# A change to a kernel

A Trainium2 kernel in raw Bass. Each change is traced through the code before it is run; then its result is given, and at the end why.

## The inputs

From the reference program:

~~~python
kernel_name = 'mk_macaron_d1_jaxref_r8_4f45bb'
~~~

The reference program's inputs, by name, type and shape:

~~~text
L0_attn_x: float32 [8, 1024, 128]
L0_attn_time_decay: float32 [128]
L0_attn_time_first: float32 [128]
L0_attn_time_mix_k: float32 [1, 1, 128]
L0_attn_time_mix_v: float32 [1, 1, 128]
L0_attn_time_mix_r: float32 [1, 1, 128]
L0_attn_Wk: float32 [128, 128]
L0_attn_Wv: float32 [128, 128]
L0_attn_Wr: float32 [128, 128]
L0_attn_Wo: float32 [128, 128]
L0_ffn_Wq: float32 [128, 512]
L0_ffn_Wkv: float32 [128, 1024]
L0_ffn_Ws: float32 [128, 8]
L0_ffn_Wo: float32 [8, 64, 128]
L0_ffn_bo: float32 [8, 128]
~~~

## The kernel

This version passes the check below. Parts that the changes do not touch are left out, as marked.

~~~python
from contextlib import ExitStack
import concourse.bass as bass
from concourse import mybir
F32 = mybir.dt.float32
F32R = mybir.dt.float32r
BF16 = mybir.dt.bfloat16
I32 = mybir.dt.int32
U32 = mybir.dt.uint32
ALU = mybir.AluOpType
ACT = mybir.ActivationFunctionType
AX = mybir.AxisListType
P = 128
NB, T, C = 8, 1024, 128
NT = T // P
H, DH, TOPK = 8, 64, 3
NS = (TOPK * T + H * (P - 1)) // P
SLOTS = NS * P
EPS = 1e-5
NEG_INF = -1e38
SCALE = DH ** -0.5
GATE_CHAIN, WKV_CHAIN = 46, 7
WORK = 6336
AHEAD, SCORED, BEHIND = 3, 2, 2
STATS_STEP, LN_STEP, TURN_STEP, LOGIT_STEP, RANK_STEP, KEY_STEP = 4, 8, 8, 9, 15, NS - SCORED
VALUE_TILES = {-3: (0, 1, 2), -2: (3, 4, 5), -1: (6, 7)}
class Chain:
    def __init__(self, eng, sem, start, passed=None):
        self.eng, self.sem, self.start, self.passed, self.n = eng, sem, start, passed, 0
    def done(self, ins):
        self.n += 1
        ins.then_inc(self.sem, 1)
    def wait(self):
        self.eng.wait_ge(self.sem, self.start + self.n)
        if self.passed is not None:
            self.eng.sem_inc(self.passed, 1)
    def link(self, ins):
        self.done(ins)
        self.wait()
class Tile:
    def __init__(self, t, least, half):
        self.t, self.least, self.par, self.same = t, least, least % 2, half
    def live(self):
        return 0 <= self.least < NS
class Step:
    def __init__(self, s, i=None):
        self.s, self.i = s, i
    def tile(self, c):
        t = self.s + c
        if self.i is None:
            return Tile(t, t, t // 2)
        return Tile(self.i * 2 + t, t, self.i + t // 2)
def pipeline(eng, step, between):
    s = -AHEAD
    for stop, looped in ((10, 0), (14, 1), (16, 0), (26, 1), (NS + BEHIND, 0)):
        if looped:
            with eng.Fori(0, (stop - s) // 2) as i:
                for par in range(2):
                    step(Step(s + par, i))
            s = stop
        while s < stop:
            between(s)
            step(Step(s))
            s += 1
def build(nc, x_in, time_decay, time_first, mix_k, mix_v, mix_r, rk_w, rv_w, rr_w, ro_w,
          q_w, kv_w, s_w, o_w, o_b, out):
    ctx = ExitStack()
    with ctx:
        def sb(name, shape, dt=F32):
            return ctx.enter_context(nc.sbuf_tensor(name, shape, dt))
        def sem(name):
            return ctx.enter_context(nc.semaphore(name))
        x_slots = nc.dram_tensor("x_slots", (2 * SLOTS, C), F32, kind="Internal").ap()
        y_slots = nc.dram_tensor("y_slots", (2 * SLOTS, C), F32, kind="Internal").ap()
        x = sb("x", [P, NB * T])
        with ExitStack() as early:
            def lent(name, n):
                return early.enter_context(nc.sbuf_tensor(name, [P, n], F32))
# ... lines 78 to 85 left out
        V = sb("V", [P, H, NT, 2, DH], F32R)
        xn = sb("xn", [P, NT * C])
# ... lines 88 to 93 left out
        GT = sb("GT", [P, H, C])
        wv = sb("wv", [P, H * DH])
        wo = sb("wo", [P, H * C])
        bias = sb("bias", [NT * H, T])
        gT = sb("gT", [NT * H, P])
# ... lines 99 to 110 left out
        stats = sb("stats", [P, NT, 6])
        mv = sb("mv", [P, NT, 2])
        rstd = sb("rstd", [P, 2, NT])
# ... lines 114 to 129 left out
        at = 0
        def take(*shape):
            nonlocal at
            n = 1
            for d in shape:
                n *= d
            names = "abc"[:len(shape)]
            v = work[:, at:at + n]
            at += n
            if len(shape) > 1:
                v = v.rearrange(f"p ({' '.join(names)}) -> p {' '.join(names)}", **dict(zip(names, shape)))
            return v
# ... lines 142 to 148 left out
        y_sb = take(2, C)
        assert at <= work.shape[1], at
        at = 0
        wq_raw, wk_raw = take(512), take(512)
        wqT, wkT = take(H, C)[0:DH], take(H, C)[0:DH]
        zeros = take(C)
        rw_raw = take(4, C)
        ones_f, ones_h, iota_f = take(P), take(H, H), take(32 * H // 4 * 4)
        iota_i = iota_f.bitcast(I32)
        assert at <= work.shape[1]
        S = ctx.enter_context(nc.psum_tensor("S", [P, 2, T], F32))
        TP = ctx.enter_context(nc.psum_tensor("TP", [P, T], F32))
        OB = ctx.enter_context(nc.psum_tensor("OB", [P, 512], F32))
        MB = ctx.enter_context(nc.psum_tensor("MB", [P, 512], F32))
        xT_ps, y_ps, gT_ps = MB[:, 0:128], MB[:, 128:256], MB[0:NT * H, 256:384]
        logit_ps, rank_ps, count_ps = MB[:, 384:448], MB[:, 384:448], MB[:, 448:456]
        o_ps = OB[:, 0:2 * P]
        loaded, x_loaded, zeroed, consts, pool_setup = sem("loaded"), sem("x_loaded"), sem("zeroed"), sem("consts"), sem("pool_setup")
        w_turned, w_copied = sem("w_turned"), sem("w_copied")
        g_made, g_copied = sem("g_made"), sem("g_copied")
        cols_made, bias_made = sem("cols_made"), sem("bias_made")
        stats_made, mv_made, rstd_made, xn_made = sem("stats_made"), sem("mv_made"), sem("rstd_made"), sem("xn_made")
        xn_turned, xT_made = sem("xn_turned"), sem("xT_made")
        logits_made, eg_made, eg1_made, sg_made = sem("logits_made"), sem("eg_made"), sem("eg1_made"), sem("sg_made")
        mask_made, rank_made, rank_copied = sem("mask_made"), sem("rank_made"), sem("rank_copied")
        slots_made, scattered = sem("slots_made"), sem("scattered")
        a_made, a_hi_made, a_lo_made = sem("a_made"), sem("a_hi_made"), sem("a_lo_made")
        v_made, v_hi_made, v_lo_made = sem("v_made"), sem("v_hi_made"), sem("v_lo_made")
        xs_loaded = [sem(f"xs_loaded{i}") for i in range(2)]
        xs_turned, xs_hi_made, xs_lo_made = sem("xs_turned"), sem("xs_hi_made"), sem("xs_lo_made")
        s_made, max_made, p_made = sem("s_made"), sem("max_made"), sem("p_made")
        p_turned, pT_hi_made, pT_lo_made = sem("p_turned"), sem("pT_hi_made"), sem("pT_lo_made")
        v_now_made, o_made, rden_made, oT_made = sem("v_now_made"), sem("o_made"), sem("rden_made"), sem("oT_made")
        oT_half, y_made, y_copied = sem("oT_half"), sem("y_made"), sem("y_copied")
        dense_made, gT_turned, gT_made, b_made, b_added = (sem("dense_made"), sem("gT_turned"), sem("gT_made"),
                                                           sem("b_made"), sem("b_added"))
        y_stored = [sem(f"y_stored{i}") for i in range(2)]
        y_gathered, ffn_done = [sem(f"y_gathered{j}") for j in range(TOPK)], sem("ffn_done")
# ... lines 187 to 194 left out
        passed = sem("passed")
        NCONST = 13
        NLOAD = 1 + 6 + 4 + 5
        NDMA = TOPK * NT * 16
        COMBINE = 8
        block = ctx.enter_context(nc.Block())
        V_all = V[:, :, :, :, :].rearrange("p h n a d -> p (h n a d)")
        def head_on(eng, b, t):
            return nc.values_load(head_of[0:1, bass.ds((b % 2) * 32 + t, 1)], engines=[eng.engine], min_val=0, max_val=H - 1,
                                  skip_runtime_bounds_check_because="it counts the heads that start no later than the "
                                  "tile, less one: head 0 always does, and there are H")
        def key_heads(s):
            return range(2 * (s - KEY_STEP), 2 * (s - KEY_STEP) + 2)
        def runs(eng, layer, run):
            with eng.Fori(0, NB - 1) as b:
                run(b, b + layer * NB, True)
            run(NB - 1, NB - 1 + layer * NB, False)
        @block.sync
        def _(sp):
            def load_x(b, sem):
                sp.dma_start(x[:, b * T:(b + 1) * T].rearrange("p (n c) -> p n c", c=C),
                             x_in[b].rearrange("(n p) c -> p n c", p=P)).then_inc(sem, 16)
# ... lines 217 to 225 left out
            for n in range(NT):
                sp.dma_start(bias[n * H:(n + 1) * H, n * C:(n + 1) * C], o_b).then_inc(bias_made, 16)
            for i, w in enumerate((rk_w, rv_w, rr_w, ro_w)):
                sp.dma_start(rw_raw[:, i, :], w).then_inc(loaded, 16)
# ... lines 230 to 234 left out
            for half in (x_slots[0:SLOTS], x_slots[SLOTS:2 * SLOTS], y_slots[SLOTS:2 * SLOTS]):
                sp.dma_start(half.rearrange("(n p) c -> p n c", p=P),
                             zeros.unsqueeze(1).broadcast_to([P, NS, C])).then_inc(zeroed, 16)
            for b in range(1, NB):
                load_x(b, x_loaded)
            def load(b, f, a):
                first = (b % 2) * SLOTS
                sp.dma_start(xs[:, a.par, :], x_slots[bass.ds(first + a.t * P, P), :]).then_inc(xs_loaded[a.par], 16)
            def load_first_two(b, f):
                sp.wait_ge(scattered, (f + 1) * NDMA)
                for t in range(2):
                    load(b, f, Tile(t, t, 0))
            def run(b, f, more):
                def step(st):
                    a = st.tile(AHEAD + 1)
                    if a.least >= 2 and a.live():
                        sp.wait_ge(xs_turned, f * NS + a.t - 1)
                        load(b, f, a)
                    if more and st.s == NS:
                        sp.wait_ge(xs_turned, f * NS + NS)
                        load_first_two(b + 1, f + 1)
                    y = st.tile(-BEHIND)
                    if y.live():
                        sp.wait_ge(y_copied, f * NS + y.t + 1)
                        sp.dma_start(y_slots[bass.ds((b % 2) * SLOTS + y.t * P, P), :], y_sb[:, y.par, :]).then_inc(y_stored[y.par], 16)
                pipeline(sp, step, lambda s: None)
            for layer in range(2):
# ... lines 262 to 265 left out
        def _(pool):
# ... lines 267 to 285 left out
            def root(r):
                pool.wait_ge(mv_made, r + 1)
                pool.sem_inc(passed, 1)
                pool.tensor_scalar(rstd[:, 0, :], mv[:, :, 1], EPS, None, ALU.add).then_inc(pow_chain, 1)
                pool.wait_ge(pow_chain, r + 1)
                pool.tensor_tensor(rstd[:, 1, :], rstd[:, 0, :], powr[:, :], ALU.pow).then_inc(rstd_made, 1)
            def gates(b, f, first=False):
                ch = Chain(pool, gate_chain, f * GATE_CHAIN, passed)
                low = lower[:, :, :].unsqueeze(1).broadcast_to([P, NT, H, H])
                def total(src, tmp, dst):
                    ch.link(pool.tensor_tensor(tmp[..., 0:4], src[..., 0:4], src[..., 4:8], ALU.add))
                    ch.link(pool.tensor_tensor(tmp[..., 0:2], tmp[..., 0:2], tmp[..., 2:4], ALU.add))
                    ch.link(pool.tensor_tensor(dst, tmp[..., 0:1], tmp[..., 1:2], ALU.add))
                def by_head(i):
                    return small[:, i, :].rearrange("p (n h) -> p n h", h=H)
# ... lines 301 to 318 left out
                ch.link(pool.tensor_scalar(half, sg, 0.5, None, ALU.mult))
                pool.tensor_tensor(dense_w, mask, half, ALU.mult).then_inc(dense_made, 1)
                pool.tensor_copy(mask_b[:, :, :], mask).then_inc(mask_made, 1)
                ch.link(pool.tensor_tensor(c1, mask.unsqueeze(2).broadcast_to([P, NT, H, H]), low, ALU.mult))
# ... lines 323 to 356 left out
                total(pick, tmp, slot_f[:, :, :].unsqueeze(3))
                pool.tensor_scalar(slot_next[:, :, :], slot_f[:, :, :], flip[:, 0:1], None, ALU.add).then_inc(slots_made, 1)
                pool.wait_ge(slots_made, f + 1)
                pool.sem_inc(passed, 1)
# ... lines 361 to 363 left out
                for j in range(TOPK):
                    for n in range(NT):
                        pool.indirect_dma_start(
                            out=x_slots, out_offset=bass.IndirectOffsetOnAxis(ap=slot_next[:, j, n:n + 1], axis=0),
                            in_=xn[:, n * C:(n + 1) * C], in_offset=None).then_inc(scattered, 16)
                ch.link(pool.tensor_tensor(pick, sel, half.unsqueeze(1).broadcast_to(each), ALU.mult))
                total(pick, tmp, gate_next[:, :, :].unsqueeze(3))
                assert ch.n == GATE_CHAIN, ch.n
            def turn_over(f):
                ch = Chain(pool, add_chain, f * COMBINE)
                ch.done(pool.tensor_copy(slot_now[:, :, :], slot_next[:, :, :]))
                ch.link(pool.tensor_copy(gate_now[:, :, :], gate_next[:, :, :]))
            def gather(f, j):
                for n in range(NT):
                    pool.indirect_dma_start(
                        out=y_got[:, j % 2, n * C:(n + 1) * C], out_offset=None, in_=y_slots,
                        in_offset=bass.IndirectOffsetOnAxis(ap=slot_now[:, j, n:n + 1], axis=0)).then_inc(y_gathered[j], 16)
            def gather_two(f):
                pool.wait_ge(y_stored[0], (f + 1) * (16 * 16))
                pool.wait_ge(y_stored[1], (f + 1) * (15 * 16))
                pool.sem_inc(passed, 1)
                gather(f, 0)
                gather(f, 1)
            def combine(b, f):
                xb = x[:, bass.ds(b * T, T)]
                ch = Chain(pool, add_chain, f * COMBINE + 2, passed)
                pool.wait_ge(b_added, f + 1)
                for j in range(TOPK):
                    y = y_got[:, j % 2, :].rearrange("p (n c) -> p n c", c=C)
                    pool.wait_ge(y_gathered[j], (f + 1) * (NT * 16))
                    g = gate_now[:, j, :].unsqueeze(2).broadcast_to([P, NT, C])
                    ch.link(pool.tensor_tensor(y, y, g, ALU.mult))
                    ch.link(pool.tensor_tensor(xb, xb, y_got[:, j % 2, :], ALU.add))
                    if j + 2 < TOPK:
                        pool.sem_inc(passed, 1)
                        gather(f, j + 2)
                assert ch.n == COMBINE - 2
                pool.sem_inc(ffn_done, 1)
            def ffn(layer):
                f0 = layer * NB
                if layer == 0:
                    root(0)
                gates(0, f0, layer == 0)
                turn_over(f0)
                def run(b, f, more):
                    if more:
                        root(f + (layer * NB + 1))
                        gates(b + 1, f + 1)
                    elif layer == 0:
                        return
                    gather_two(f)
                    combine(b, f)
                    if layer == 1:
                        xb = x[:, bass.ds(b * T, T)]
                        pool.dma_start(out[bass.ds(b, 1)].rearrange("o (n p) c -> p (o n) c", p=P),
                                       xb.rearrange("p (n c) -> p n c", c=C)).then_inc(stored, 16)
                    if more:
                        turn_over(f + 1)
                runs(pool, layer, run)
            pool.wait_ge(g_copied, 1)
            ffn(0)
            def time_mix(b):
                root(b + (NB + 1))
                pool.wait_ge(p_scanned, b + 1)
                pool.tensor_tensor(new_w[:, :], k[:, :], pp[:, 1:1 + T], ALU.subtract).then_inc(arg_made_p, 1)
                pool.wait_ge(p_out_made, b + 1)
                pool.tensor_tensor(old_u[:, :], pp[:, 0:T], p_out[:, :], ALU.subtract).then_inc(arg_made_p, 1)
                pool.wait_ge(exp_made, b * 4 + 2)
                pool.tensor_tensor(kv_w_new[:, :], new_w[:, :], v[:, :], ALU.mult).then_inc(kv_made, 1)
                pool.wait_ge(exp_made, b * 4 + 4)
                pool.tensor_tensor(kv_u_new[:, :], new_u[:, :], v[:, :], ALU.mult).then_inc(kv_made, 1)
            root(NB)
            gather_two(NB - 1)
# ... lines 437 to 443 left out
        def _(act):
            act.wait_ge(w_turned, 1)
            act.activation(wqT.rearrange("p h c -> p (h c)"), S[0:DH, 0, :], ACT.Copy).then_inc(w_copied, 1)
            act.activation(wkT.rearrange("p h c -> p (h c)"), S[0:DH, 1, :], ACT.Copy).then_inc(w_copied, 1)
            act.activation(rw_T[:, :, :].rearrange("p a b -> p (a b)"), TP[:, 0:512], ACT.Copy).then_inc(w_copied, 1)
            act.wait_ge(g_made, 1)
            act.activation(GT[:, :, :].rearrange("p h c -> p (h c)"), S[:, 0, :], ACT.Copy, scale=SCALE).then_inc(g_copied, 1)
            act.wait_ge(loaded, 16 * NLOAD)
            act.activation(cols[:, 5:6], cols[:, 0:1], ACT.Exp).then_inc(cols_made, 1)
            def transpose_out(r):
                act.wait_ge(xn_turned, r + 1)
                act.activation(xT[:, 1:1 + T], TP[:, :], ACT.Copy).then_inc(xT_made, 1)
            def gate_exp(f):
                act.wait_ge(logits_made, f + 1)
                act.activation(eg, logit_ps, ACT.Exp, scale=-1.0).then_inc(eg_made, 1)
            def rank_copy(f):
                act.wait_ge(rank_made, f + 1)
                act.activation(ranks_sb[:, :], MB[:, 384:456], ACT.Copy).then_inc(rank_copied, 1)
            def keys(f, heads):
                for h in heads:
                    act.wait_ge(a_made, f * H + (h + 1))
                    act.activation(A_hi[:, h * T:(h + 1) * T], S[:, h % 2, :], ACT.Copy).then_inc(a_hi_made, 1)
            def values(f, tiles):
                for n in tiles:
                    act.wait_ge(v_made, f * NT + (n + 1))
                    act.activation(V[:, :, n, 0, :], TP[:, (n % 2) * 512:(n % 2) * 512 + 512].rearrange("p (h d) -> p h d", h=H),
                                   ACT.Copy).then_inc(v_hi_made, 1)
            def weights_turned_out(f):
                act.wait_ge(gT_turned, f + 1)
                act.activation(gT[:, :], gT_ps, ACT.Copy).then_inc(gT_made, 1)
            def run(layer, b, f, more):
                act.wait_ge(slots_made, f + 1)
                act.sem_inc(passed, 1)
                def step(st):
                    a, e, p, y = (st.tile(c) for c in (AHEAD, 1, 0, -BEHIND))
                    if more and st.s > KEY_STEP:
                        keys(f + 1, key_heads(st.s - 1))
                    if p.live():
                        for i in range(2):
                            act.wait_ge(p_turned, (f * NS + p.t) * 2 + (i + 1))
                            if p.least >= 2:
                                act.wait_ge(o_made, f * NS + p.t - 1)
                            act.activation(pT_hi[:, p.par, i * 512:(i + 1) * 512], TP[:, i * 512:(i + 1) * 512],
                                           ACT.Copy).then_inc(pT_hi_made, 1)
                    if e.live():
                        act.wait_ge(max_made, f * NS + e.t + 1)
                        if e.least >= 2:
                            act.wait_ge(p_turned, (f * NS + e.t) * 2 - 2)
                        act.activation(probs[:, e.par, :], S[:, e.par, :], ACT.Exp, bias=mx[:, e.par:e.par + 1],
                                       accum_out=den[:, bass.ds(e.t, 1)]).then_inc(p_made, 1)
                    if y.live():
                        act.wait_ge(y_made, f * NS + y.t + 1)
                        act.wait_ge(rden_made, f * NS + y.t + 1)
                        if a.live():
                            act.wait_ge(xs_turned, f * NS + a.t + 1)
                        if more and st.s == LOGIT_STEP:
                            gate_exp(f + 1)
                        if more and st.s == RANK_STEP:
                            rank_copy(f + 1)
                            weights_turned_out(f + 1)
                        if y.least >= 2:
                            act.wait_ge(y_stored[y.par], (f * (16 - y.par) + y.same) * 16)
                        act.activation(y_sb[:, y.par, :], y_ps, ACT.Copy, scale=rden[:, y.par:y.par + 1]).then_inc(y_copied, 1)
                    if a.live():
                        act.wait_ge(xs_turned, f * NS + a.t + 1)
                        if a.least >= 2:
                            act.wait_ge(s_made, f * NS + a.t - 1)
                        act.activation(xs_hi[:, a.par, :], xT_ps, ACT.Copy).then_inc(xs_hi_made, 1)
                    if p.live():
                        in_V = act.snap(head_on(act, b, p.t) * (NT * 2 * DH))
                        act.activation(V_now[:, p.par, :], V_all[:, bass.ds(in_V, NT * 2 * DH)].bitcast(F32),
                                       ACT.Copy).then_inc(v_now_made, 1)
                    if more and st.s == TURN_STEP:
                        transpose_out(f + (layer * NB + 1))
                    if st.s in VALUE_TILES:
                        values(f, VALUE_TILES[st.s])
                pipeline(act, step, lambda s: None)
                if more:
                    keys(f + 1, key_heads(NS + BEHIND - 1))
            def ffn(layer):
                f0 = layer * NB
                if layer == 0:
                    transpose_out(0)
                    gate_exp(0)
                rank_copy(f0)
                weights_turned_out(f0)
                keys(f0, range(H))
                runs(act, layer, lambda b, f, more: run(layer, b, f, more))
            ffn(0)
            def front(b):
                act.wait_ge(xn_turned, b + (NB + 1))
                act.activation(xT[:, 1:1 + 512], OB[:, :], ACT.Copy)
                act.activation(xT[:, 513:1 + T], MB[:, :], ACT.Copy).then_inc(xT_made, 1)
            def copy_kvr(b, first):
                act.wait_ge(kvr_made, b * 3 + 1)
                act.activation(k[:, :], S[:, 0, :], ACT.Copy).then_inc(kvr_copied, 1)
                act.wait_ge(kvr_made, b * 3 + 2)
                if not first:
                    act.wait_ge(kv_made, b * 2)
                act.activation(v[:, :], S[:, 1, :], ACT.Copy).then_inc(kvr_copied, 1)
                act.wait_ge(kvr_made, b * 3 + 3)
                if not first:
                    act.wait_ge(div_made, b + 0)
                act.activation(e_r[:, :], TP[:, :], ACT.Exp, scale=-1.0).then_inc(kvr_copied, 1)
            def time_mix(b, more):
                for to, made, n in ((old_w, arg_made, 1), (new_w, arg_made_p, 1), (new_u, arg_made, 2), (old_u, arg_made_p, 2)):
                    act.wait_ge(made, b * 2 + n)
                    act.activation(to[:, :], to[:, :], ACT.Exp).then_inc(exp_made, 1)
                front(b + 1)
                if more:
                    copy_kvr(b + 1, False)
                else:
                    gate_exp(NB)
# ... lines 557 to 563 left out
        def _(dve):
            dve.memset(bias[:, :], 0.0).then_inc(bias_made, 1)
            dve.wait_ge(cols_made, 1)
            dve.wait_ge(consts, NCONST)
            dve.tensor_scalar(cols[:, 5:6], cols[:, 5:6], -1.0, None, ALU.mult).then_inc(cols_made, 1)
            dve.wait_ge(cols_made, 2)
            def norm_stats(b, r):
                for n in range(NT):
                    ins = dve.bn_stats(stats[:, n, :], x[:, bass.ds(b * T + n * C, C)])
                ins.then_inc(stats_made, 1)
                dve.wait_ge(stats_made, r + 1)
                dve.sem_inc(passed, 1)
                for n in range(NT):
                    ins = dve.bn_aggr(mv[:, n, :], stats[:, n, :])
                ins.then_inc(mv_made, 1)
            def norm_apply(b, r):
                dve.wait_ge(rstd_made, r + 1)
                for n in range(NT):
                    ins = dve.tensor_scalar(xn[:, n * C:(n + 1) * C], x[:, bass.ds(b * T + n * C, C)],
                                            mv[:, n, 0:1], rstd[:, 1, n:n + 1], ALU.subtract, ALU.mult)
                ins.then_inc(xn_made, 1)
            def gate_scores(f):
                dve.wait_ge(eg_made, f + 1)
                dve.tensor_scalar(eg, eg, 1.0, None, ALU.add).then_inc(eg1_made, 1)
                dve.wait_ge(eg1_made, f + 1)
                dve.reciprocal(sg.rearrange("p n h -> p (n h)"), eg).then_inc(sg_made, 1)
            def keys(f, heads):
                for h in heads:
                    dve.wait_ge(a_hi_made, f * H + (h + 1))
                    dve.tensor_tensor(A_lo[:, h * T:(h + 1) * T], S[:, h % 2, :],
                                      A_hi[:, h * T:(h + 1) * T].bitcast(F32), ALU.subtract).then_inc(a_lo_made, 1)
            def values(f, tiles):
                for n in tiles:
                    dve.wait_ge(v_hi_made, f * NT + (n + 1))
                    dve.tensor_tensor(V[:, :, n, 1, :], TP[:, (n % 2) * 512:(n % 2) * 512 + 512].rearrange("p (h d) -> p h d", h=H),
                                      V[:, :, n, 0, :].bitcast(F32), ALU.subtract).then_inc(v_lo_made, 1)
            def add_bias(b, f):
                dve.wait_ge(b_made, f + 1)
                xb = x[:, bass.ds(b * T, T)]
                dve.tensor_tensor(xb, TP[:, :], xb, ALU.add).then_inc(b_added, 1)
            def run(layer, b, f, more):
                def step(st):
                    o = st.tile(-BEHIND)
                    if o.live():
                        dve.wait_ge(p_made, f * NS + o.t + 1)
                        if o.least >= 2:
                            dve.wait_ge(y_copied, f * NS + o.t - 1)
                        dve.reciprocal(rden[:, o.par:o.par + 1], den[:, bass.ds(o.t, 1)]).then_inc(rden_made, 1)
                        dve.wait_ge(o_made, f * NS + o.t + 1)
                        dve.tensor_copy(oT[:, o.par, :], o_ps[:, 0:P]).then_inc(oT_half, 1)
                        dve.wait_ge(oT_half, f * NS + o.t + 1)
                        dve.tensor_tensor(oT[:, o.par, :], o_ps[:, P:2 * P], oT[:, o.par, :], ALU.add).then_inc(oT_made, 1)
                    if more and st.s > KEY_STEP:
                        keys(f + 1, key_heads(st.s - 1))
                    p = st.tile(0)
                    if p.live():
                        for i in range(2):
                            part = slice(i * 512, (i + 1) * 512)
                            dve.wait_ge(pT_hi_made, (f * NS + p.t) * 2 + (i + 1))
                            dve.tensor_tensor(pT_lo[:, p.par, part], TP[:, part], pT_hi[:, p.par, part].bitcast(F32),
                                              ALU.subtract).then_inc(pT_lo_made, 1)
                    m = st.tile(SCORED)
                    if m.live():
                        dve.wait_ge(s_made, f * NS + m.t + 1)
                        dve.tensor_reduce(mx[:, m.par:m.par + 1], S[:, m.par, :], AX.X, ALU.max, negate=True).then_inc(max_made, 1)
                    a = st.tile(AHEAD)
                    if a.live():
                        dve.wait_ge(xs_hi_made, f * NS + a.t + 1)
                        dve.tensor_tensor(xs_lo[:, a.par, :], xT_ps, xs_hi[:, a.par, :].bitcast(F32),
                                          ALU.subtract).then_inc(xs_lo_made, 1)
                    if more and st.s == LOGIT_STEP:
                        gate_scores(f + 1)
                    if more and st.s == RANK_STEP:
                        add_bias(b + 1, f + 1)
                    if st.s in VALUE_TILES:
                        values(f, VALUE_TILES[st.s])
                def between(s):
                    if more and s == STATS_STEP:
                        norm_stats(b + 1, f + (layer * NB + 1))
                    if more and s == LN_STEP:
                        dve.wait_ge(scattered, (f + 1) * NDMA)
                        norm_apply(b + 1, f + (layer * NB + 1))
                pipeline(dve, step, between)
                if more:
                    keys(f + 1, key_heads(NS + BEHIND - 1))
            def ffn(layer):
                if layer == 0:
                    norm_stats(0, 0)
                    norm_apply(0, 0)
                    gate_scores(0)
                add_bias(0, layer * NB)
                keys(layer * NB, range(H))
                dve.wait_ge(x_loaded, 16 * (NB - 1))
                runs(dve, layer, lambda b, f, more: run(layer, b, f, more))
            def mix_weights():
                for i in range(3):
                    now, last = w_now[:, i * C:(i + 1) * C], w_last[:, i * C:(i + 1) * C]
                    dve.tensor_scalar(now, rw_T[:, i, :], cols[:, 2 + i:3 + i], None, ALU.mult).then_inc(mix_made, 1)
                    dve.wait_ge(mix_made, 2 * i + 1)
                    dve.tensor_tensor(last, rw_T[:, i, :], now, ALU.subtract).then_inc(mix_made, 1)
                dve.memset(pp[:, 0:1], NEG_INF).then_inc(mix_made, 1)
                dve.memset(aa[:, 0:1], 0.0).then_inc(mix_made, 1)
                dve.memset(bb[:, 0:1], 0.0).then_inc(mix_made, 1)
                dve.wait_ge(mix_made, 9)
            def add_out(b):
                dve.wait_ge(ro_made, b + 1)
                for i, bank in enumerate((OB, MB)):
                    xb = x[:, bass.ds(b * T + i * 512, 512)]
                    ins = dve.tensor_tensor(xb, bank[:, :], xb, ALU.add)
                ins.then_inc(wkv_done, 1)
            def time_mix(b, first, more):
# ... lines 675 to 679 left out
                dve.wait_ge(kvr_copied, b * 3 + 1)
                dve.tensor_tensor_scan(p_new, w.broadcast_to([P, T]), k[:, :], NEG_INF, ALU.add, ALU.max).then_inc(p_scanned, 1)
                dve.wait_ge(p_scanned, b + 1)
                dve.scalar_tensor_tensor(out=old_w[:, :], in0=p_old, scalar=w, in1=p_new,
                                         op0=ALU.add, op1=ALU.subtract).then_inc(arg_made, 1)
                dve.scalar_tensor_tensor(out=p_out[:, :], in0=k[:, :], scalar=u, in1=p_old,
                                         op0=ALU.add, op1=ALU.max).then_inc(p_out_made, 1)
                dve.wait_ge(p_out_made, b + 1)
                dve.scalar_tensor_tensor(out=new_u[:, :], in0=k[:, :], scalar=u, in1=p_out[:, :],
                                         op0=ALU.add, op1=ALU.subtract).then_inc(arg_made, 1)
                if not first:
                    add_out(b - 1)
# ... lines 692 to 694 left out
                dve.wait_ge(kv_made, b * 2 + 1)
                ch.link(dve.tensor_tensor_scan(aa[:, 1:1 + T], old_w[:, :], kv_w_new[:, :], 0.0, ALU.mult, ALU.add))
                dve.wait_ge(exp_made, b * 4 + 4)
                ch.link(dve.tensor_tensor(bb[:, 0:T], old_u[:, :], bb[:, 0:T], ALU.mult))
                ch.done(dve.tensor_tensor(aa[:, 0:T], old_u[:, :], aa[:, 0:T], ALU.mult))
                ch.link(dve.tensor_tensor(den_u[:, :], bb[:, 0:T], new_u[:, :], ALU.add))
                dve.wait_ge(kvr_copied, b * 3 + 3)
                dve.scalar_tensor_tensor(out=p_out[:, :], in0=e_r[:, :], scalar=1.0, in1=den_u[:, :],
                                         op0=ALU.add, op1=ALU.mult).then_inc(div_made, 1)
                dve.wait_ge(kv_made, b * 2 + 2)
                ch.done(dve.tensor_tensor(kv_u_new[:, :], aa[:, 0:T], kv_u_new[:, :], ALU.add))
                dve.wait_ge(div_made, b + 1)
                if not more:
                    gate_scores(NB)
                ch.link(dve.reciprocal(p_out[:, :], p_out[:, :]))
                assert ch.n == WKV_CHAIN, ch.n
                dve.tensor_tensor(rw[:, :], kv_u_new[:, :], p_out[:, :], ALU.mult).then_inc(rw_made, 1)
            dve.wait_ge(cols_made, 2)
            dve.wait_ge(loaded, 16 * NLOAD)
            dve.wait_ge(g_copied, 1)
            ffn(0)
            dve.wait_ge(ffn_done, NB - 1)
            mix_weights()
            norm_stats(0, NB)
            norm_apply(0, NB)
            time_mix(0, True, True)
            dve.wait_ge(ffn_done, NB)
            with dve.Fori(1, NB - 1) as b:
                time_mix(b, False, True)
            time_mix(NB - 1, False, False)
            add_out(NB - 1)
            ffn(1)
        @block.tensor
        def _(pe):
# ... lines 729 to 739 left out
            ins.then_inc(g_made, 1)
            pe.wait_ge(g_copied, 1)
            pe.wait_ge(bias_made, 1 + NT * 16)
            def turn(r):
                pe.wait_ge(xn_made, r + 1)
                for n in range(NT):
                    ins = pe.transpose(TP[:, n * P:(n + 1) * P], xn[:, n * C:(n + 1) * C], ident[:, :])
                ins.then_inc(xn_turned, 1)
            def xT_tile(n):
                return xT[:, 1 + n * P:1 + (n + 1) * P]
            def logits(f):
                for n in range(NT):
                    ins = pe.matmul(logit_ps[:, n * H:(n + 1) * H], xT_tile(n), ws[:, :], start=True, stop=True)
                ins.then_inc(logits_made, 1)
            def ranks(f):
                pe.wait_ge(dense_made, f + 1)
                pe.sem_inc(passed, 1)
                pe.transpose(gT_ps, dense[:, :], ident[:, :]).then_inc(gT_turned, 1)
                pe.wait_ge(mask_made, f + 1)
                m = mask_b[:, :, :].rearrange("p n h -> p (n h)")
                pe.matmul(rank_ps, tri[:, :], m, start=True, stop=False, skip_group_check=True)
                for d in range(1, NT):
                    pe.matmul(rank_ps[:, d * H:NT * H], ones[:, :], m[:, 0:(NT - d) * H], start=False,
                              stop=(d == NT - 1), skip_group_check=True)
                for n in range(NT):
                    ins = pe.matmul(count_ps, ones[:, :], mask_b[:, n, :], start=(n == 0), stop=(n == NT - 1))
                ins.then_inc(rank_made, 1)
            def biases(f):
                pe.wait_ge(gT_made, f + 1)
                for i in range(2):
                    ins = pe.matmul(TP[:, i * 512:(i + 1) * 512], gT[:, :], bias[:, i * 512:(i + 1) * 512], start=True, stop=True)
                ins.then_inc(b_made, 1)
            def keys(f, heads):
                for h in heads:
                    if h >= 2:
                        pe.wait_ge(a_lo_made, f * H + (h - 1))
                    for i in range(2):
                        ins = pe.matmul(S[:, h % 2, i * 512:(i + 1) * 512], GT[:, h, :],
                                        xT[:, 1 + i * 512:1 + (i + 1) * 512], start=True, stop=True)
                    ins.then_inc(a_made, 1)
            def values(f, tiles):
                for n in tiles:
                    if n >= 2:
                        pe.wait_ge(v_lo_made, f * NT + (n - 1))
                    pe.matmul(TP[:, (n % 2) * 512:(n % 2) * 512 + 512], xT_tile(n), wv[:, :],
                              start=True, stop=True).then_inc(v_made, 1)
            def run(layer, b, f, more):
                r = f + (layer * NB + 1)
                pe.wait_ge(slots_made, f + 1)
                pe.sem_inc(passed, 1)
                def step(st):
                    a, q, p, o, y = (st.tile(c) for c in (AHEAD, SCORED, 0, -1, -BEHIND))
                    if p.live():
                        pe.wait_ge(p_made, f * NS + p.t + 1)
                        if more and st.s == TURN_STEP + 1:
                            pe.wait_ge(xT_made, r + 1)
                        if more and st.s == RANK_STEP + 1:
                            pe.wait_ge(b_added, f + 2)
                        for i in range(2):
                            if p.least >= 1:
                                pe.wait_ge(pT_lo_made, (f * NS + p.t) * 2 + (i - 1))
                            else:
                                pe.wait_ge(v_lo_made, (f + 1) * NT)
                            for n in range(4 * i, 4 * i + 4):
                                ins = pe.transpose(TP[:, n * P:(n + 1) * P], probs[:, p.par, n * P:(n + 1) * P], ident[:, :])
                            ins.then_inc(p_turned, 1)
                    if q.live():
                        in_A = pe.snap(head_on(pe, b, q.t) * T)
                    if q.live():
# ... lines 809 to 813 left out
                        for n, (xx, A) in enumerate(((xs_hi, A_hi), (xs_lo, A_hi), (xs_hi, A_lo))):
                            for i in range(2):
                                ins = pe.matmul(S[:, q.par, i * 512:(i + 1) * 512], xx[:, q.par, :],
                                                A[:, bass.ds(in_A + i * 512, 512)], start=(n == 0), stop=(n == 2))
                        ins.then_inc(s_made, 1)
                    if y.live():
                        in_wo = pe.snap(head_on(pe, b, y.t) * C)
                    if y.live():
                        pe.wait_ge(oT_made, f * NS + y.t + 1)
                        if y.least >= 1:
                            pe.wait_ge(y_copied, f * NS + y.t)
                    if a.least >= 1 and a.least <= NS:
                        pe.wait_ge(xs_lo_made, f * NS + a.t)
                    if more and st.s == LOGIT_STEP:
                        logits(f + 1)
                    if more and st.s == RANK_STEP:
                        ranks(f + 1)
                    if y.live():
                        pe.matmul(y_ps, oT[:, y.par, :], wo[:, bass.ds(in_wo, C)], start=True, stop=True).then_inc(y_made, 1)
                    if a.live():
                        pe.wait_ge(xs_loaded[a.par], (f * (16 - a.par) + a.same + 1) * 16)
                        pe.transpose(xT_ps, xs[:, a.par, :], ident[:, :]).then_inc(xs_turned, 1)
                    if o.live():
                        pe.wait_ge(pT_lo_made, (f * NS + o.t) * 2 + 2)
                        pe.wait_ge(v_now_made, f * NS + o.t + 1)
                        if o.least >= 1:
                            pe.wait_ge(oT_made, f * NS + o.t)
                        for n in range(NT):
                            ins = pe.matmul(o_ps, V_now[:, o.par, n * 2 * DH:(n + 1) * 2 * DH], pT[:, o.par, :, n * P:(n + 1) * P],
                                            start=(n == 0), stop=(n == NT - 1))
                        ins.then_inc(o_made, 1)
                    if st.s in VALUE_TILES:
                        values(f, VALUE_TILES[st.s])
                    if more and st.s >= KEY_STEP:
                        pe.wait_ge(p_made, (f + 1) * NS)
                        keys(f + 1, key_heads(st.s))
                    if more and st.s == RANK_STEP:
                        pe.wait_ge(pT_lo_made, (f * NS + (RANK_STEP + 1)) * 2)
                        biases(f + 1)
                    if more and st.s == TURN_STEP:
                        pe.wait_ge(pT_lo_made, (f * NS + (TURN_STEP + 1)) * 2)
                        turn(r)
                pipeline(pe, step, lambda s: None)
                pe.wait_ge(y_copied, (f + 1) * NS)
            def ffn(layer):
                f0, r0 = layer * NB, 2 * layer * NB
                if layer == 0:
                    turn(r0)
                    pe.wait_ge(xT_made, r0 + 1)
                    logits(f0)
                    pe.wait_ge(eg_made, f0 + 1)
                ranks(f0)
                pe.wait_ge(rank_copied, f0 + 1)
                biases(f0)
                pe.wait_ge(b_added, f0 + 1)
                keys(f0, range(H))
                runs(pe, layer, lambda b, f, more: run(layer, b, f, more))
            ffn(0)
            def turn_apart(b):
                pe.wait_ge(xn_made, b + (NB + 1))
                for n in range(NT):
                    bank = (OB, MB)[n // 4]
                    ins = pe.transpose(bank[:, (n % 4) * P:(n % 4 + 1) * P], xn[:, n * C:(n + 1) * C], ident[:, :])
                ins.then_inc(xn_turned, 1)
                pe.wait_ge(xT_made, b + (NB + 1))
            def front(b, first):
                turn_apart(b)
                for i, dst in enumerate((S[:, 0, :], S[:, 1, :], TP[:, :])):
                    if not first:
                        pe.wait_ge(kvr_copied, b * 3 + (i - 2))
                    for c in range(2):
                        pe.matmul(dst[:, c * 512:(c + 1) * 512], w_now[:, i * C:(i + 1) * C],
                                  xT[:, 1 + c * 512:1 + (c + 1) * 512], start=True, stop=False)
                        ins = pe.matmul(dst[:, c * 512:(c + 1) * 512], w_last[:, i * C:(i + 1) * C],
                                        xT[:, c * 512:(c + 1) * 512], start=False, stop=True)
                    ins.then_inc(kvr_made, 1)
            def out_rows(b):
                pe.wait_ge(rw_made, b + 1)
                for n in range(NT):
                    bank = (OB, MB)[n // 4]
                    ins = pe.matmul(bank[:, (n % 4) * C:(n % 4 + 1) * C], rw[:, n * P:(n + 1) * P], rw_T[:, 3, :],
                                    start=True, stop=True)
                ins.then_inc(ro_made, 1)
# ... lines 897 to 907 left out
_INS = ['L0_attn_x', 'L0_attn_time_decay', 'L0_attn_time_first', 'L0_attn_time_mix_k', 'L0_attn_time_mix_v',
        'L0_attn_time_mix_r', 'L0_attn_Wk', 'L0_attn_Wv', 'L0_attn_Wr', 'L0_attn_Wo', 'L0_ffn_Wq', 'L0_ffn_Wkv',
        'L0_ffn_Ws', 'L0_ffn_Wo', 'L0_ffn_bo']
_OUTS = [((8, 1024, 128), 'float32')]
def kernel(**inputs):
# ... lines 913 to 918 left out
    for name in _INS:
        a = _np.ascontiguousarray(inputs[name])
        arrays[f"in_{name}_dram"] = a
        args.append(nc.dram_tensor(f"in_{name}_dram", a.shape, _mybir.dt.from_np(a.dtype), kind="ExternalInput").ap())
    for i, (shape, dtype) in enumerate(_OUTS):
        dt = _mybir.dt.from_np(_np.dtype(dtype))
        args.append(nc.dram_tensor(f"out_{i}_dram", shape, dt, kind="ExternalOutput").ap())
# ... lines 926 to 930 left out
~~~

## The check

Each version is built for the chip and then run in the instruction-level simulator with its race detector on. The run must end, and the outputs must be finite and agree with the reference within bounds. A version can fail by a data race, a semaphore race, a deadlock, NaN or inf, wrong values, a read of memory that it has not written, or a refusal by the build. The simulator fills memory that was never written with NaN and refuses most reads of bytes that still belong to an earlier tile.

## Change 1, to the kernel above

~~~diff
--- before.py
+++ after.py
@@ -21,7 +21,7 @@
 GATE_CHAIN, WKV_CHAIN = 46, 7
 WORK = 6336
 AHEAD, SCORED, BEHIND = 3, 2, 2
-STATS_STEP, LN_STEP, TURN_STEP, LOGIT_STEP, RANK_STEP, KEY_STEP = 4, 8, 8, 9, 15, NS - SCORED
+TURN_STEP, LOGIT_STEP, RANK_STEP, BIAS_STEP, KEY_STEP = 8, 9, 15, 16, NS - SCORED
 VALUE_TILES = {-3: (0, 1, 2), -2: (3, 4, 5), -1: (6, 7)}
 class Chain:
     def __init__(self, eng, sem, start, passed=None):
@@ -51,7 +51,7 @@
         return Tile(self.i * 2 + t, t, self.i + t // 2)
 def pipeline(eng, step, between):
     s = -AHEAD
-    for stop, looped in ((10, 0), (14, 1), (16, 0), (26, 1), (NS + BEHIND, 0)):
+    for stop, looped in ((10, 0), (14, 1), (16, 0), (24, 1), (NS + BEHIND, 0)):
         if looped:
             with eng.Fori(0, (stop - s) // 2) as i:
                 for par in range(2):
@@ -160,7 +160,7 @@
         TP = ctx.enter_context(nc.psum_tensor("TP", [P, T], F32))
         OB = ctx.enter_context(nc.psum_tensor("OB", [P, 512], F32))
         MB = ctx.enter_context(nc.psum_tensor("MB", [P, 512], F32))
-        xT_ps, y_ps, gT_ps = MB[:, 0:128], MB[:, 128:256], MB[0:NT * H, 256:384]
+        xT_ps, y_ps, gT_ps, b_ps = MB[:, 0:128], MB[:, 128:256], MB[0:NT * H, 256:384], MB[:, 256:384]
         logit_ps, rank_ps, count_ps = MB[:, 384:448], MB[:, 384:448], MB[:, 448:456]
         o_ps = OB[:, 0:2 * P]
         loaded, x_loaded, zeroed, consts, pool_setup = sem("loaded"), sem("x_loaded"), sem("zeroed"), sem("consts"), sem("pool_setup")
@@ -168,7 +168,7 @@
         g_made, g_copied = sem("g_made"), sem("g_copied")
         cols_made, bias_made = sem("cols_made"), sem("bias_made")
         stats_made, mv_made, rstd_made, xn_made = sem("stats_made"), sem("mv_made"), sem("rstd_made"), sem("xn_made")
-        xn_turned, xT_made = sem("xn_turned"), sem("xT_made")
+        centred, xn_turned, xT_made = sem("centred"), sem("xn_turned"), sem("xT_made")
         logits_made, eg_made, eg1_made, sg_made = sem("logits_made"), sem("eg_made"), sem("eg1_made"), sem("sg_made")
         mask_made, rank_made, rank_copied = sem("mask_made"), sem("rank_made"), sem("rank_copied")
         slots_made, scattered = sem("slots_made"), sem("scattered")
@@ -387,7 +387,7 @@
             def combine(b, f):
                 xb = x[:, bass.ds(b * T, T)]
                 ch = Chain(pool, add_chain, f * COMBINE + 2, passed)
-                pool.wait_ge(b_added, f + 1)
+                pool.wait_ge(b_added, (f + 1) * NT)
                 for j in range(TOPK):
                     y = y_got[:, j % 2, :].rearrange("p (n c) -> p n c", c=C)
                     pool.wait_ge(y_gathered[j], (f + 1) * (NT * 16))
@@ -408,6 +408,16 @@
                 def run(b, f, more):
                     if more:
                         root(f + (layer * NB + 1))
+                        pool.wait_ge(scattered, (f + 1) * NDMA)
+                        pool.sem_inc(passed, 1)
+                        normed = xn[:, :].rearrange("p (n c) -> p n c", c=C)
+                        pool.tensor_tensor(normed, x[:, bass.ds((b + 1) * T, T)].rearrange("p (n c) -> p n c", c=C),
+                                           mv[:, :, 0:1].broadcast_to([P, NT, C]), ALU.subtract).then_inc(centred, 1)
+                        pool.wait_ge(centred, f + (1 - layer))
+                        pool.wait_ge(rstd_made, f + (layer * NB + 2))
+                        pool.sem_inc(passed, 1)
+                        pool.tensor_tensor(normed, normed, rstd[:, 1, :].unsqueeze(2).broadcast_to([P, NT, C]),
+                                           ALU.mult).then_inc(xn_made, 1)
                         gates(b + 1, f + 1)
                     elif layer == 0:
                         return
@@ -576,6 +586,18 @@
                 for n in range(NT):
                     ins = dve.bn_aggr(mv[:, n, :], stats[:, n, :])
                 ins.then_inc(mv_made, 1)
+            def norm_stats_step(b, r, s):
+                n = s + AHEAD
+                if n < NT:
+                    ins = dve.bn_stats(stats[:, n, :], x[:, bass.ds(b * T + n * C, C)])
+                    if n == NT - 1:
+                        ins.then_inc(stats_made, 1)
+                elif n == NT:
+                    dve.wait_ge(stats_made, r + 1)
+                    dve.sem_inc(passed, 1)
+                    for m in range(NT):
+                        ins = dve.bn_aggr(mv[:, m, :], stats[:, m, :])
+                    ins.then_inc(mv_made, 1)
             def norm_apply(b, r):
                 dve.wait_ge(rstd_made, r + 1)
                 for n in range(NT):
@@ -600,7 +622,7 @@
             def add_bias(b, f):
                 dve.wait_ge(b_made, f + 1)
                 xb = x[:, bass.ds(b * T, T)]
-                dve.tensor_tensor(xb, TP[:, :], xb, ALU.add).then_inc(b_added, 1)
+                dve.tensor_tensor(xb, TP[:, :], xb, ALU.add).then_inc(b_added, NT)
             def run(layer, b, f, more):
                 def step(st):
                     o = st.tile(-BEHIND)
@@ -629,20 +651,18 @@
                     a = st.tile(AHEAD)
                     if a.live():
                         dve.wait_ge(xs_hi_made, f * NS + a.t + 1)
+                        if more and BIAS_STEP <= st.s < BIAS_STEP + NT:
+                            at = (b + 1) * T + (st.tile(-BIAS_STEP).t) * C
+                            dve.tensor_tensor(x[:, bass.ds(at, C)], b_ps, x[:, bass.ds(at, C)], ALU.add).then_inc(b_added, 1)
                         dve.tensor_tensor(xs_lo[:, a.par, :], xT_ps, xs_hi[:, a.par, :].bitcast(F32),
                                           ALU.subtract).then_inc(xs_lo_made, 1)
                     if more and st.s == LOGIT_STEP:
                         gate_scores(f + 1)
-                    if more and st.s == RANK_STEP:
-                        add_bias(b + 1, f + 1)
                     if st.s in VALUE_TILES:
                         values(f, VALUE_TILES[st.s])
                 def between(s):
-                    if more and s == STATS_STEP:
-                        norm_stats(b + 1, f + (layer * NB + 1))
-                    if more and s == LN_STEP:
-                        dve.wait_ge(scattered, (f + 1) * NDMA)
-                        norm_apply(b + 1, f + (layer * NB + 1))
+                    if more:
+                        norm_stats_step(b + 1, f + (layer * NB + 1), s)
                 pipeline(dve, step, between)
                 if more:
                     keys(f + 1, key_heads(NS + BEHIND - 1))
@@ -711,7 +731,6 @@
                 dve.tensor_tensor(rw[:, :], kv_u_new[:, :], p_out[:, :], ALU.mult).then_inc(rw_made, 1)
             dve.wait_ge(cols_made, 2)
             dve.wait_ge(loaded, 16 * NLOAD)
-            dve.wait_ge(g_copied, 1)
             ffn(0)
             dve.wait_ge(ffn_done, NB - 1)
             mix_weights()
@@ -793,8 +812,6 @@
                         pe.wait_ge(p_made, f * NS + p.t + 1)
                         if more and st.s == TURN_STEP + 1:
                             pe.wait_ge(xT_made, r + 1)
-                        if more and st.s == RANK_STEP + 1:
-                            pe.wait_ge(b_added, f + 2)
                         for i in range(2):
                             if p.least >= 1:
                                 pe.wait_ge(pT_lo_made, (f * NS + p.t) * 2 + (i - 1))
@@ -828,6 +845,10 @@
                         logits(f + 1)
                     if more and st.s == RANK_STEP:
                         ranks(f + 1)
+                    if more and BIAS_STEP <= st.s < BIAS_STEP + NT:
+                        if st.s == BIAS_STEP:
+                            pe.wait_ge(gT_made, f + 2)
+                        pe.matmul(b_ps, gT[:, :], bias[:, bass.ds((st.tile(-BIAS_STEP).t) * C, C)], start=True, stop=True)
                     if y.live():
                         pe.matmul(y_ps, oT[:, y.par, :], wo[:, bass.ds(in_wo, C)], start=True, stop=True).then_inc(y_made, 1)
                     if a.live():
@@ -847,9 +868,6 @@
                     if more and st.s >= KEY_STEP:
                         pe.wait_ge(p_made, (f + 1) * NS)
                         keys(f + 1, key_heads(st.s))
-                    if more and st.s == RANK_STEP:
-                        pe.wait_ge(pT_lo_made, (f * NS + (RANK_STEP + 1)) * 2)
-                        biases(f + 1)
                     if more and st.s == TURN_STEP:
                         pe.wait_ge(pT_lo_made, (f * NS + (TURN_STEP + 1)) * 2)
                         turn(r)
@@ -865,7 +883,7 @@
                 ranks(f0)
                 pe.wait_ge(rank_copied, f0 + 1)
                 biases(f0)
-                pe.wait_ge(b_added, f0 + 1)
+                pe.wait_ge(b_added, (f0 + 1) * NT)
                 keys(f0, range(H))
                 runs(pe, layer, lambda b, f, more: run(layer, b, f, more))
             ffn(0)
~~~

### Trace

1. The diff, hunk by hunk.
 - Constants: STATS_STEP and LN_STEP go, and BIAS_STEP = 16 arrives.
 - `pipeline`: the second looped stretch is 16..24 instead of 16..26.
 - PSUM: `b_ps` names MB[:, 256:384], over `gT_ps`. A semaphore `centred` is added.
 - Pool: `combine` waits b_added at (f+1)*NT; pool now computes xn for b+1 through `centred` and incs xn_made.
 - DVE: `norm_stats_step` spreads bn_stats over steps; `add_bias` incs b_added by NT; eight per-block adds from b_ps replace the call at RANK_STEP; the norm_apply in `between` goes; the g_copied wait before ffn(0) goes.
 - PE: the b_added wait at RANK_STEP+1 goes; eight matmuls go into b_ps; `biases(f + 1)` at RANK_STEP goes with its pT_lo_made wait; the ffn wait becomes (f0+1)*NT.

2. Loop split. NS = (3072+1016)//128 = 31, so KEY_STEP is 29 and the last stop is 33. The loop from 16 to 24 runs 4 trips of two, with st.s = 16 or 17 on every trip. `BIAS_STEP <= st.s < BIAS_STEP + NT` therefore holds 8 times, and st.tile(-16).t is i*2+0 or i*2+1, which gives 0..7. Step 24 is unrolled and fails the test. Had the stop stayed at 26, ten blocks would have run; the new stop fits exactly. The repeated `if st.s == BIAS_STEP` wait is harmless, since gT_made only grows.

3. Does b_ps collide in MB? PE writes it after `pe.wait_ge(xs_lo_made, f * NS + a.t)` and the wait on y_copied, so the previous step's readers are done. ACT reads y_ps and xT_ps only after xs_turned, whose transpose is issued after the b_ps matmul; PE matmuls complete in program order. DVE reads b_ps after xs_hi_made a.t+1, which follows ACT's last MB read of the step. The next PE write waits xs_lo_made, whose instruction follows the add in DVE's FIFO. The Trainium skill's rule of guarding PSUM by bank and quadrant is met by these waits.

4. Is gT_ps overwritten before ACT reads it? `weights_turned_out(f + 1)` at step 15 incs gT_made to f+2, and PE at step 16 waits `gT_made, f + 2`. The copy is finished. Each b_ps matmul is start=True, stop=True, and no accumulation in MB is open across it (the rank groups close within `ranks`). Its operands are gT [64,128] and bias [64,128 columns], giving a legal [128,128] output.

5. Pool's normalisation. At layer 0, f=0: root(1) waits mv_made 2; scattered waits NDMA, so the scatter's reads of xn are over; centred waits 1; rstd_made waits 2. At f=6 centred waits 7. At layer 1, f=8: root(17), centred waits 8+1-1 = 8 (seven earlier plus this one), and rstd_made waits 18 = r+1. The counts agree. Operands are all SBUF, legal for GpSimd. PE's turn still waits `xn_made, r + 1`.

6. Does pool read x[b+1] while DVE adds bias to it? The DVE adds depend on gT_made, then gT_turned, then dense_made, which pool makes in `gates`, after its wait on `centred`. That orders them.

7. Statistics. `between` runs for s = -3..9, so n = 0..12: bn_stats at n = 0..7 (s = -3..4), bn_aggr at s = 5. At 14, 15 and 24..32 n exceeds 8 and nothing is issued. One stats_made inc and one mv_made inc per call match the old counts. mv_made at step 5 needs nothing that pool does only after root, so no cycle arises there.

8. The removed `dve.wait_ge(g_copied, 1)`. The next DVE work is norm_stats(0, 0), into stats and mv, which are outside `work`. norm_apply(0, 0) writes xn after rstd_made, which pool issues only after `pool.wait_ge(g_copied, 1)`. gate_scores follows eg_made, behind PE's own g_copied wait. Nothing printed loses its order.

9. b_added. Layer 0: add_bias gives 8, then seven batches of 8 give 64. The printed waits are 8 on PE and (f+1)*8 in `combine`; layer 1 expects 72 after its add_bias. The arithmetic is right. `then_inc(b_added, NT)` adds 8 at once from a compute engine, where the Trainium skill gives 1 for compute semaphores; whether a larger step is refused is not shown by the code, so no verdict rests on it.

10. b_made is the count left over. Who incs it? Only `biases`: `ins.then_inc(b_made, 1)`. Who waits? `add_bias`: `dve.wait_ge(b_made, f + 1)`, unchanged. Before the change, layer 0 ran biases(0) and, through `run`, biases(1)..biases(7), so b_made was 8 at the end of layer 0, and biases(8) made it 9, just what add_bias(0, 8) wants. After the change the `biases(f + 1)` call is gone, and the replacement `pe.matmul(b_ps, ...)` carries no then_inc.

11. New trace of b_made. Layer 0: biases(0) makes 1, add_bias(0, 0) waits 1, passes. Batches 1..7 leave it at 1. Layer 1: `biases(f0)` with f0 = 8 makes 2. DVE runs `add_bias(0, layer * NB)`, f = 8, and waits for 9. Could a left-out line supply seven more? Parts of PE's section, `run` (809-813) and its tail (897-907) among them, are unseen, but the old balance was already exact at 9 with layer 1's `biases(8)`, so unseen increments would have released the old wait early. None is suggested.

12. Who could free DVE? PE, after biases(8), stops at `pe.wait_ge(b_added, (f0 + 1) * NT)` = 72, with b_added at 64, and only DVE's blocked add raises it. Pool's layer-1 root(17) needs mv_made from DVE's `run`, also behind the wait. ACT's keys wait on a_made from PE. Every compute engine stalls, with no b_made increment left to come within reach.

13. Weighing. The bank sharing, the pool normalisation and the loop split all close. The b_made shortfall, 2 against 9, is met on every schedule at the entry of the second ffn layer, after the time mix. A refusal of the increment of 8 is only a remote alternative. The forecast is a hang: DVE waits for ever on b_made and PE on b_added.

Verdict before the run: it deadlocks (chance of passing: 4 in 100).

### Result

The version deadlocked.

~~~text
DeadlockException: Deadlock detected!
simulate(): machine quiescent with 48 timeline(s) still parked — deadlock:
  core 0 I-14405: parked on SemWait { wait: SyncWait { sync_type: semaphore, id: 155, ant_name: Some("b_added"), wait_mode: sem_ge_imm, wait_value: Some(72), wait_reg: None }, receive_overhead_ns: 29 }
  core 0 I-18358: parked on SemWait { wait: SyncWait { sync_type: semaphore, id: 135, ant_name: Some("xs_turned"), wait_mode: sem_ge_reg, wait_value: None, wait_reg: Some("SP_tmp_758") }, receive_overhead_ns: 0 }
  core 0 I-2505: parked on SemWait { wait: SyncWait { sync_type: semaphore, id: 112, ant_name: Some("mv_made"), wait_mode: sem_ge_reg, wait_value: None, wait_reg: Some("Pool_tmp_2502") }, receive_overhead_ns: 8 }
[cut]
~~~

## Trying a fix

Steps 10 to 12 found it: the first parked line is PE's `b_added` wait for 72, held behind DVE's `b_made` wait for 9, with only 2 made. The `xs_turned` and `mv_made` lines follow; DVE's line is cut. `add_bias` must count one increment per layer.

~~~diff
--- before.py
+++ after.py
@@ -621,5 +621,5 @@
                                       V[:, :, n, 0, :].bitcast(F32), ALU.subtract).then_inc(v_lo_made, 1)
             def add_bias(b, f):
-                dve.wait_ge(b_made, f + 1)
+                dve.wait_ge(b_made, f // NB + 1)
                 xb = x[:, bass.ds(b * T, T)]
                 dve.tensor_tensor(xb, TP[:, :], xb, ALU.add).then_inc(b_added, NT)
~~~

`add_bias` is called only with the Python integers 0 and 8, so it now waits for 1 and 2, exactly what `biases` supplies. Its increment of `NT` then lifts `b_added` from 64 to 72 and frees PE. The per-block adds keep their own `xs_hi_made` ordering. The remaining risk is a second fault in layer 1, which has not run: recounted, `centred` reaches 8 and `rstd_made` 18 at its first batch, so that risk looks small. Chance of passing: 88 in 100.

The patched version passed the check.

The run confirms that 1 and 2 are the counts to wait for at `add_bias`, and nothing behind that wait fails the check; the patched version was not run on a chip. The patch cures the fault and gives up no overlap and no part of the change. The forecast says "layer 1, which has not run", but PE had passed `biases(f0)` there before it parked. No hunk was tested alone.

## Why change 1 failed

The deciding rule comes from the code: a wait on an absolute count needs that many increments from the calls that remain. Before the change, the `biases(f + 1)` call of every batch with a successor kept `b_made` in step with `f`, so a wait written in terms of `f` was exact in both layers. On a chip the count would also fall short and the run would hang (not run).

The trace in hindsight. Steps 10 to 12 decided it, and they hold. The message also shows the `mv_made` wait that step 12 expected.

Step 9's doubt is settled as far as the simulator goes: the failing version was built and ran to the parked wait, and the patched version keeps `.then_inc(b_added, NT)` and passes; a chip was not run. Steps 2 to 7 fit the pass, which keeps the `b_ps` sharing, Pool's normalisation and the loop split. Step 11 reasoned about left-out lines from the old exact balance of 9, and the result agrees.

To carry over. When a change removes calls that increment a semaphore, recount that semaphore over the whole program against every remaining absolute wait, including those in lines the diff leaves untouched and in later layers.
